# A change to a kernel

A Trainium2 kernel in Tile for eight cores. Each change is traced through the code before it is run; then its result is given, and at the end why.

## The reference

~~~python
import numpy as np
import jax
import jax.numpy as jnp
def _softmax(x, axis=-1):
    return jax.nn.softmax(x, axis=axis)
def _gelu(x):
    return jax.nn.gelu(x, approximate=True)
def _silu(x):
    return jax.nn.silu(x)
def _sigmoid(x):
    return jax.nn.sigmoid(x)
def _layernorm(x, axis=-1, eps=1e-05):
    m = jnp.mean(x, axis=axis, keepdims=True)
    v = jnp.var(x, axis=axis, keepdims=True)
    return (x - m) / jnp.sqrt(v + eps)
def _scatter_add(tgt, idx, src, axis=0):
    return tgt.at[idx].add(src)
def _segment_sum(src, seg, n):
    return jax.ops.segment_sum(src, seg, n)
kernel_name = 'mk_xattn_ffn_d1_seqx_r4_b990bf'
def setup_float32(seed: int=0):
    np.random.seed(seed)
    _w = jnp.asarray
    def _rec_inputs():
        import jax
        import jax.numpy as jnp
        _rk = jax.random.key(0)
        x = -0.000125 + 0.9999 * jax.random.normal(jax.random.fold_in(_rk, 1), (4, 512, 512), jnp.float32)
        _lenS = 512 - jax.random.randint(jax.random.fold_in(_rk, 7), (4,), 0, max(1, 512 // 4) + 1, jnp.int32)
        _lenS2 = 1024 - jax.random.randint(jax.random.fold_in(_rk, 8), (4,), 0, max(1, 1024 // 4) + 1, jnp.int32)
        _ctx_2048P = jax.random.normal(jax.random.fold_in(_rk, 11), (4, 16, 512), jnp.float32)
        _ctx_2048c = jax.random.dirichlet(jax.random.fold_in(_rk, 511), 0.3 * jnp.ones((16,), jnp.float32), (4, 1024))
        _ctx_2048t = jnp.einsum('bsk,bkd->bsd', _ctx_2048c, _ctx_2048P)
        _ctx_2048t = _ctx_2048t * jax.lax.rsqrt(jnp.mean(jnp.square(_ctx_2048t)) + 1e-12) * 0.953939
        ctx_2048 = -1.52775e-05 + 0.999936 * (_ctx_2048t + 0.3 * jax.random.normal(jax.random.fold_in(_rk, 611), (4, 1024, 512), jnp.float32))
        return (x, ctx_2048)
    x, ctx_2048 = _rec_inputs()
    def _L0_xattn_setup():
        import jax, jax.numpy as jnp
        import numpy as np
        EPS = 1e-06
        NUM_HEADS = 16
        def _feature_map(x):
            return jnp.where(x > 0, x + 1.0, jnp.exp(x))
        key = jax.random.key(0)
        ks = jax.random.split(key, 7)
        B, L, S, D = (4, 1024, 1024, 512)
        sc = 1.0 / np.sqrt(D)
        return {'query': jax.random.normal(ks[0], (B, L, D), jnp.float32), 'kv': jax.random.normal(ks[1], (B, S, D), jnp.float32), 'Wq': jax.random.normal(ks[2], (D, D), jnp.float32) * sc, 'Wg': jax.random.normal(ks[3], (D, D), jnp.float32) * sc, 'bg': jnp.ones((D,), jnp.float32), 'Wkv': jax.random.normal(ks[4], (2 * D, D), jnp.float32) * sc, 'Wo': jax.random.normal(ks[5], (D, D), jnp.float32) * sc}
    _L0_xattn_all = _L0_xattn_setup()
    _L0_xattn_in = {k: v for k, v in _L0_xattn_all.items() if k in ('Wq', 'Wg', 'bg', 'Wkv', 'Wo')}
    del _L0_xattn_all
    def _L0_ffn_setup():
        import jax, jax.numpy as jnp
        import numpy as np
        K_TOP = 2
        key = jax.random.key(0)
        k0, k1, k2 = jax.random.split(key, 3)
        B, S, D, E, F = (4, 512, 512, 8, 512)
        x = jax.random.normal(k0, (B, S, D), dtype=jnp.float32)
        Wr = jax.random.normal(k1, (D, E), dtype=jnp.float32) * 0.02
        We = jax.random.normal(k2, (E, D, F), dtype=jnp.float32) * 0.02
        be = jnp.zeros((E, F), dtype=jnp.float32)
        return {'x': x, 'Wr': Wr, 'We': We, 'be': be}
    _L0_ffn_all = _L0_ffn_setup()
    _L0_ffn_in = {k: v for k, v in _L0_ffn_all.items() if k in ('Wr', 'We', 'be')}
    del _L0_ffn_all
    return {'x': x, 'ctx_2048': ctx_2048, 'L0_xattn_Wq': _L0_xattn_in['Wq'], 'L0_xattn_Wg': _L0_xattn_in['Wg'], 'L0_xattn_bg': _L0_xattn_in['bg'], 'L0_xattn_Wkv': _L0_xattn_in['Wkv'], 'L0_xattn_Wo': _L0_xattn_in['Wo'], 'L0_ffn_Wr': _L0_ffn_in['Wr'], 'L0_ffn_We': _L0_ffn_in['We'], 'L0_ffn_be': _L0_ffn_in['be']}
def reference_float32(x, ctx_2048, L0_xattn_Wq, L0_xattn_Wg, L0_xattn_bg, L0_xattn_Wkv, L0_xattn_Wo, L0_ffn_Wr, L0_ffn_We, L0_ffn_be):
    import jax
    import jax.numpy as jnp
    def _L0_xattn_ref(query, kv, Wq, Wg, bg, Wkv, Wo):
        import jax, jax.numpy as jnp
        import numpy as np
        EPS = 1e-06
        NUM_HEADS = 16
        def _feature_map(x):
            return jnp.where(x > 0, x + 1.0, jnp.exp(x))
        B, L, D = query.shape
        S = kv.shape[1]
        H = NUM_HEADS
        hd = D // H
        q = query @ Wq.T
        gate = jax.nn.sigmoid(query @ Wg.T + bg)
        kvp = kv @ Wkv.T
        k, v = jnp.split(kvp, 2, axis=-1)
        q = _feature_map(q.reshape(B, L, H, hd).transpose(0, 2, 1, 3))
        k = _feature_map(k.reshape(B, S, H, hd).transpose(0, 2, 1, 3))
        v = v.reshape(B, S, H, hd).transpose(0, 2, 1, 3)
        kv_summary = jnp.einsum('bhsd,bhse->bhde', k, v)
        k_sum = k.sum(axis=-2)
        z = 1.0 / (jnp.einsum('bhld,bhd->bhl', q, k_sum)[..., None] + EPS)
        attn = jnp.einsum('bhld,bhde->bhle', q, kv_summary) * z
        attn = attn.transpose(0, 2, 1, 3).reshape(B, L, D)
        out = attn * gate @ Wo.T
        return out
    def _L0_ffn_ref(x, Wr, We, be):
        import jax, jax.numpy as jnp
        import numpy as np
        K_TOP = 2
        logits = jnp.einsum('bsd,de->bse', x, Wr)
        w, sel = jax.lax.top_k(logits, K_TOP)
        w = jax.nn.softmax(w, axis=-1)
        E = We.shape[0]
        gate = jnp.einsum('bsk,bske->bse', w, jax.nn.one_hot(sel, E, dtype=w.dtype))
        out = jnp.zeros(x.shape[:2] + (We.shape[2],), dtype=x.dtype)
        for e in range(E):
            out = out + gate[..., e:e + 1] * (jnp.einsum('bsd,df->bsf', x, We[e]) + be[e])
        return out
    x = x + _L0_xattn_ref(_layernorm(x, axis=-1), ctx_2048, L0_xattn_Wq, L0_xattn_Wg, L0_xattn_bg, L0_xattn_Wkv, L0_xattn_Wo)
    x = x + _L0_ffn_ref(_layernorm(x, axis=-1), L0_ffn_Wr, L0_ffn_We, L0_ffn_be)
    return x
_drawn_inputs = setup_float32
def setup_float32(seed=0):
    import zlib
    import numpy as np
    out = dict(_drawn_inputs(seed))
    spreads = {'L0_xattn_bg': (1.0, 0.2), 'L0_ffn_be': (0.0, 0.1)}
    factors = {}
    for name, (base, spread) in spreads.items():
        noise = np.random.default_rng([zlib.crc32(name.encode()), seed]).standard_normal(out[name].shape)
        drawn = base * np.exp(spread * noise) if base else spread * noise
        out[name] = jnp.asarray(drawn.astype(out[name].dtype))
    for name, factor in factors.items():
        out[name] = (out[name] * factor).astype(out[name].dtype)
    return out
def setup_inputs():
    return {k: jnp.asarray(v).astype(jnp.bfloat16) for k, v in setup_float32(0).items()}
def reference(**inputs):
    out = reference_float32(**{k: v.astype(jnp.float32) for k, v in inputs.items()})
    return jax.tree.map(lambda v: v.astype(jnp.bfloat16), out)
~~~

## The kernel

This version passes the check below. Lines that stand in the diff are not repeated here, as marked.

~~~python
import contextlib
from concourse import bass, mybir
from concourse.libnrt import (
    PhysicalAddress,
    get_dma_mask_from_physical,
    logical_to_physical_core_id,
)
BF = mybir.dt.bfloat16
F32 = mybir.dt.float32
AF = mybir.ActivationFunctionType
ALU = mybir.AluOpType
WARM = 20
EPS2_HI = 134.0 * 2.0**-26
def input_shard_spec():
    return {
        "x": (("core_a", "core_b"), "hbm", None),
# ... lines 17 to 23 stand in the diff
    with tc.manual_schedule(engines={ET.PE, ET.Activation, ET.DVE, ET.SP, ET.Pool}):
        _body(tc, ins, outs)
def _body(tc, ins, outs):
    nc = tc.nc
    out = outs[0]
    x, ctx = ins["x"], ins["ctx_2048"]
    Wq, Wg, bg = ins["L0_xattn_Wq"], ins["L0_xattn_Wg"], ins["L0_xattn_bg"]
    Wkv, Wo = ins["L0_xattn_Wkv"], ins["L0_xattn_Wo"]
    Wr, We, be = ins["L0_ffn_Wr"], ins["L0_ffn_We"], ins["L0_ffn_be"]
    groups = [list(range(8))]
    with (
        tc.sbuf_pool(name="const", bufs=1) as cp,
        tc.sbuf_pool(name="work", bufs=2) as wp,
        tc.psum_pool(name="ps", bufs=4) as pp,
        contextlib.ExitStack() as es,
    ):
        def mm_tile(shape, name):
            return pp.tile(shape, F32, tag="mm", bufs=4, name=name)
        def tp_tile(shape, name, dt=BF):
            return pp.tile(shape, dt, tag="tp", bufs=2, name=name)
        ctx_sb = cp.tile([128, 4, 512], BF, name="ctx_sb")
# ... lines 45 to 51 stand in the diff
        bg4 = cp.tile([4, 128], BF, name="bg4")
        def rows(ap):
            return ap.rearrange("(j p) d -> p j d", p=128)
        ctx_r, wkv_r = rows(ctx[0]), rows(Wkv)
        nc.scalar.dma_start(out=ctx_sb[:, 0, :], in_=ctx_r[:, 0, :])
        nc.sync.dma_start(out=wkv_sb[:, 0:2, :], in_=wkv_r[:, 0:2, :])
        nc.sync.dma_start(out=wkv_sb[:, 2:4, :], in_=wkv_r[:, 2:4, :])
        nc.scalar.dma_start(out=ctx_sb[:, 1, :], in_=ctx_r[:, 1, :])
# ... lines 60 to 71 stand in the diff
                tc.add_manual_dep(
                    ld.ins, after.ins.name,
                    mybir.DependencyInfo(mybir.DependencyClass.Sync, mybir.DependencyReason.DATA),
                    reason="the exchange goes first on the DMA engines")
        ident = cp.tile([128, 128], BF, name="ident")
        ones = cp.tile([128, 128], BF, name="ones")
        mhalf = cp.tile([128, 1], F32, name="mhalf")
        nc.vector.memset(ones[:], 1.0)
        nc.vector.memset(mhalf[:], -0.5)
        nc.gpsimd.affine_select(
            out=ident[:], in_=ones[:], compare_op=ALU.is_equal, fill=0.0, base=0,
            pattern=[[-1, 128]], channel_multiplier=1,
        )
        bd = cp.tile([128, 4, 128], BF, name="bd")
        ksc = cp.tile([128, 64], BF, name="ksc")
        nc.vector.memset(bd[:], 0.0)
        nc.vector.memset(ksc[:], 0.0)
# ... lines 89 to 98 stand in the diff
            nc.vector.memset(ep_[:], v)
            eps_parts.append(ep_)
        nc.gpsimd.memset(be_sb[:], 0.0)
        nc.sync.dma_start(out=be_sb[0:8, :], in_=be[:, :])
        sel = cp.tile([16, 8, 128], BF, name="sel")
        nc.gpsimd.tensor_copy(out=sel[:], in_=ident[0:16, 8:16].unsqueeze(2).to_broadcast([16, 8, 128]))
        load_expert(0)
        load_expert(1)
        warm = mm_tile([128, 128], "warm")
        for _ in range(WARM):
            nc.tensor.matmul(warm[:], lhsT=ones[:], rhs=ones[:], start=True, stop=True)
        dve_pid = nc.vector.partition_id()
        def evac(eng, dst, src):
            if eng == "v":
                nc.vector.tensor_copy(out=dst, in_=src)
            else:
                nc.scalar.copy(out=dst, in_=src)
        def transpose_pair(w_nat, ot0, wT, col0):
            ps = pp.tile([128, 4, 256], BF, tag="mm", bufs=4, name="w_ps")
            for o in range(2):
                for dt in range(4):
                    nc.tensor.transpose(
                        ps[:, dt, o * 128 : o * 128 + 128], w_nat[:, ot0 + o, dt * 128 : dt * 128 + 128], ident[:])
            evac("v", wT[:, 0:2, col0 : col0 + 256], ps[:, 0:2, :])
            evac("a", wT[:, 2:4, col0 : col0 + 256], ps[:, 2:4, :])
        def transpose_rows(src, dst, eng):
            ps = tp_tile([128, 4, 128], "tp_ps")
            for dt in range(4):
# ... lines 127 to 133 stand in the diff
            replica_groups=groups, shared_outs=[wall[:], kva[:]] + [a[:] for a in allr], sems=2 + len(chunks)))
        wkT = cp.tile([128, 4, 512], BF, name="wkT")
        wvT = cp.tile([128, 4, 512], BF, name="wvT")
        ctxT = [cp.tile([128, 4, 128], BF, name=f"ctxT{s}") for s in range(4)]
        kvpool = tc.psum_pool(name="kvpool", bufs=1)
        kp_ = kvpool.__enter__()
        kvps = kp_.tile([128, 4, 33], F32, name="kvps")
        def k_mm(s):
            kp = mm_tile([128, 512], "kp")
            for dt in range(4):
                nc.tensor.matmul(kp[:], lhsT=ctxT[s][:, dt, :], rhs=wkT[:, dt, :], start=dt == 0, stop=dt == 3)
            return kp
        def k_exp(kp):
            ek = wp.tile([128, 512], BF, name="ek")
            nc.scalar.activation(ek[:], kp[:], AF.Exp)
            return ek
        def k_ev(kp):
            return k_phi(kp, k_exp(kp))
        def k_phi(kp, ek):
            rk = wp.tile([128, 512], BF, name="rk")
            nc.vector.tensor_scalar(out=rk[:], in0=ek[:], scalar1=1.0, scalar2=None, op0=ALU.min)
            kf = wp.tile([128, 512], BF, name="kf", bufs=4)
            nc.vector.scalar_tensor_tensor(out=kf[:], in0=kp[:], scalar=0.0, in1=rk[:], op0=ALU.max, op1=ALU.add)
            return kf
        def v_tile(s):
            vp = mm_tile([128, 16, 32], "vp")
            for dt in range(4):
                nc.tensor.matmul(vp[:], lhsT=ctxT[s][:, dt, :], rhs=wvT[:, dt, :], start=dt == 0, stop=dt == 3)
            nc.scalar.copy(out=va[s][:, :, 0:32], in_=vp[:])
        def kv_acc(s, kf):
            for g in range(4):
                for j in range(4):
                    h = 4 * g + j
                    nc.tensor.matmul(
                        kvps[32 * j : 32 * j + 32, g, :], lhsT=kf[:, h * 32 : h * 32 + 32], rhs=va[s][:, h, :],
                        start=(s == 0 and g == 0), stop=(s == 3), skip_group_check=True,
                    )
        def stats(src):
            st = wp.tile([128, 6], F32, name="bn_st")
            nc.vector.bn_stats(out=st[:], in_=src)
            mv = wp.tile([128, 2], F32, name="bn_mv")
            nc.vector.bn_aggr(out=mv[:], in_=st[:])
            return mv
        def rstd(mv):
            ve = wp.tile([128, 1], F32, name="bn_ve")
            nc.gpsimd.tensor_scalar_add(ve[:], mv[:, 1:2], 1e-5)
            rs = wp.tile([128, 1], F32, name="bn_rs")
            nc.gpsimd.tensor_tensor(out=rs[:], in0=ve[:], in1=mhalf[:], op=ALU.pow)
            return rs
        transpose_pair(wkv_sb, 0, wkT, 0)
        transpose_rows(ctx_sb[:, 0, :], ctxT[0][:], "a")
        transpose_pair(wkv_sb, 2, wkT, 256)
        transpose_rows(ctx_sb[:, 1, :], ctxT[1][:], "a")
        transpose_pair(wkv_sb, 4, wvT, 0)
        kp0 = k_mm(0)
        transpose_pair(wkv_sb, 6, wvT, 256)
        w1_sb = cp.tile([128, 512], BF, name="w1_sb")
        nc.vector.tensor_copy(out=w1_sb[:], in_=w2_sb[:, bass.ds(dve_pid // 4, 1), :].rearrange("p o f -> p (o f)"))
        kf0 = k_ev(kp0)
        kp1 = k_mm(1)
        ek1 = k_exp(kp1)
        v_tile(0)
        transpose_rows(ctx_sb[:, 2, :], ctxT[2][:], "a")
# ... lines 197 to 226 stand in the diff
        kp3 = k_mm(3)
        ek3 = k_exp(kp3)
        kf2 = k_phi(kp2, ek2)
        xns = []
        for t in range(2):
            xn = wp.tile([128, 512], BF, name="xn")
            nc.vector.tensor_scalar(out=xn[:], in0=x_sb[:, t, :], scalar1=mvs_x[t][:, 0:1], scalar2=rss_x[t][:], op0=ALU.subtract, op1=ALU.mult)
            xns.append(xn)
        v_tile(2)
        kv_acc(1, kf1)
        kf3 = k_phi(kp3, ek3)
# ... lines 238 to 245 stand in the diff
        kvpool.__exit__(None, None, None)
        inc = cc.remote_dma_broadcast_einops(
            kva[:], kvc[:].rearrange("p g e -> p (g e)"), remote_sem=cc.sems[1], repeat="R p f -> S p R f")
        cc.wait_inc(cc.sems[1], inc, acquire=[kva[:]])
# ... lines 250 to 255 stand in the diff
        nc.scalar.mul(bgT[:], bps[:], 0.5)
        qf = cp.tile([128, 4, 256], BF, name="qf")
        th = cp.tile([128, 4, 256], BF, name="th")
        def q_proj(g2):
            qp = mm_tile([128, 2, 256], "qp")
            for gg in range(2):
                g = g2 * 2 + gg
                for dt in range(4):
                    nc.tensor.matmul(qp[:, gg, :], lhsT=wall[:, g, dt * 128 : dt * 128 + 128], rhs=xnT[:, dt, :], start=dt == 0, stop=dt == 3)
            return qp
        def q_exp(qp):
            eq = wp.tile([128, 2, 256], BF, name="eq")
            nc.scalar.activation(eq[:], qp[:], AF.Exp)
            return eq
        def q_phi(g2, qp, eq):
            rq = wp.tile([128, 2, 256], BF, name="rq")
            nc.vector.tensor_scalar(out=rq[:], in0=eq[:], scalar1=1.0, scalar2=None, op0=ALU.min)
            nc.vector.scalar_tensor_tensor(out=qf[:, 2 * g2 : 2 * g2 + 2, :], in0=qp[:], scalar=0.0, in1=rq[:], op0=ALU.max, op1=ALU.add)
        def g_mm(g2, ggs, gp=None):
            gp = gp or mm_tile([128, 2, 256], "gp")
            for gg in ggs:
                for dt in range(4):
                    nc.tensor.matmul(
                        gp[:, gg, :], lhsT=wall[:, 4 + g2 * 2 + gg, dt * 128 : dt * 128 + 128], rhs=xnT[:, dt, :],
                        start=dt == 0, stop=dt == 3)
            return gp
        def g_tanh(g2, gp):
            for gg in range(2):
                g = g2 * 2 + gg
                nc.scalar.activation(th[:, g, :], gp[:, gg, :], AF.Tanh, bias=bgT[:, g : g + 1], scale=0.5)
        def g_proj(g2):
            g_tanh(g2, g_mm(g2, [0, 1]))
        qp0 = q_proj(0)
        qp1 = q_proj(1)
        eq0, eq1 = q_exp(qp0), q_exp(qp1)
        g_proj(0)
        q_phi(0, qp0, eq0)
        kvs = cp.tile([128, 4, 33], BF, name="kvs")
        pair = (dve_pid // 2) * 2
# ... lines 295 to 310 stand in the diff
        agT = [cp.tile([128, 4, 128], BF, name=f"agT{t}") for t in range(2)]
        dn = tp_tile([128, 2, 16], "dn", F32)
        for t in range(2):
            for i, ep_ in enumerate(eps_parts):
                nc.tensor.matmul(dn[:, t, :], lhsT=ones[0:1, :], rhs=ep_[:, 0:16], start=i == 0, stop=False)
            for g in range(4):
                nc.tensor.matmul(dn[:, t, :], lhsT=qf[:, g, t * 128 : t * 128 + 128], rhs=ksc[:, g * 16 : g * 16 + 16], start=False, stop=g == 3)
# ... lines 318 to 324 stand in the diff
                out=zx[t][:].rearrange("p (h e) -> p h e", e=32),
                in_=zr[:, t * 16 : t * 16 + 16].unsqueeze(2).to_broadcast([128, 16, 32]))
        tgs = []
        def att_num(t):
            ts = slice(t * 128, t * 128 + 128)
            num = mm_tile([128, 4, 128], "num")
            for g in range(4):
                nc.tensor.matmul(num[:, g, :], lhsT=bd[:, g, :], rhs=qf[:, g, ts], start=True, stop=True)
            tg = wp.tile([128, 4, 128], F32, name="tg")
# ... lines 334 to 405 stand in the diff
            gt = wp.tile([128, 8], F32, name="gt")
            if t == 0:
                nc.vector.tensor_scalar(out=gt[:], in0=ge[:], scalar1=rsm[:], scalar2=rs[:], op0=ALU.mult, op1=ALU.mult)
            nc.vector.tensor_scalar(out=g16[:, 0:8], in0=ge[:], scalar1=rsm[:], scalar2=None, op0=ALU.mult)
            nc.vector.tensor_scalar(out=g16[:, 8:16], in0=ge[:], scalar1=rsm[:], scalar2=rs[:], op0=ALU.mult, op1=ALU.mult)
            gts[t], gbs[t] = gt, g16
            yield
        def gates_tr(t):
            gtp = tp_tile([16, 128], "gtp")
            nc.tensor.transpose(gtp[:], gbs[t][:], ident[:])
            gT = wp.tile([16, 128], BF, name="gT")
            nc.scalar.copy(out=gT[:], in_=gtp[:])
            gTs[t] = gT
        def bias_acc(t):
            nc.tensor.matmul(ops[t][:], lhsT=gTs[t][:], rhs=be_sb[:], start=False, stop=False, skip_group_check=True)
        gTs, gbcs, gxs = {}, [cp.tile([128, 8, 128], BF, name=f"gbc{t}") for t in range(2)], {}
        def spread(t, h):
            gp = tp_tile([128, 4, 128], "gbp", F32)
            for e in range(4):
                nc.tensor.matmul(gp[:, e, :], lhsT=sel[:, 4 * h + e, :], rhs=gTs[t][:], start=True, stop=True)
            nc.scalar.copy(out=gbcs[t][:, 4 * h : 4 * h + 4, :], in_=gp[:])
        def scale_in(t, e):
            gx = wp.tile([128, 4, 128], BF, name="gx", bufs=12)
            nc.vector.tensor_tensor(
                out=gx[:], in0=x2Ts[t][:], in1=gbcs[t][:, e, :].unsqueeze(1).to_broadcast([128, 4, 128]), op=ALU.mult)
            gxs[t, e] = gx
        def acc_mm(t, e, f0=0, n=512):
            for dt in range(4):
                nc.tensor.matmul(
                    ops[t][:, f0 : f0 + n], lhsT=gxs[t, e][:, dt, :], rhs=we_sb[e][:, dt, f0 : f0 + n],
                    start=False, stop=(e == 7 and dt == 3), skip_group_check=True)
        res = [cp.tile([128, n], BF, name=f"res{c}") for c, (t, f0, n) in enumerate(chunks)]
        chain = []
        def exp_mm(e):
            ep = mm_tile([128, 512], "ep")
            for dt in range(4):
                nc.tensor.matmul(ep[:], lhsT=x2Ts[0][:, dt, :], rhs=we_sb[e][:, dt, :], start=dt == 0, stop=dt == 3)
            return ep
        def exp_evac(e, ep):
            acc = wp.tile([128, 512], F32, name="acc", bufs=3)
            if e == 0:
                nc.vector.tensor_scalar(out=acc[:], in0=ep[:], scalar1=gts[0][:, 0:1], scalar2=None, op0=ALU.mult)
            else:
# ... lines 449 to 510 stand in the diff
            for e in range(8):
                for dt in range(4):
                    nc.tensor.matmul(
                        ep[:], lhsT=gxs[1, e][:, dt, :], rhs=we_sb[e][:, dt, f0 : f0 + n],
                        start=(e == 0 and dt == 0), stop=(e == 7 and dt == 3))
            nc.vector.tensor_tensor(out=res[c][:], in0=ep[:], in1=acc1[:, f0 - 256 : f0 - 256 + n], op=ALU.add)
        for arm in tc.SwitchCoreId([mybir.EngineType.Pool], n=512):
            rank = arm.logical % 8
            root = logical_to_physical_core_id(arm.logical - rank, arm.node_id_4, trn_type="TRN2")
            pa = PhysicalAddress.from_phys(root, node_id=arm.node_id_4)
            if rank:
                mask = get_dma_mask_from_physical(arm.pa.phys, root)
                for c in range(len(chunks)):
                    cc.remote_dma(allr[c][:, rank - 1, :], res[c][:], remote_sem=cc.sems[2 + c],
                                  pid=pa.pnc, routing_id=pa.rid, dma_engine_mask=mask)
            else:
                cc.wait_entry_barrier(synchronizes=[a[:] for a in allr])
                masks = [
                    get_dma_mask_from_physical(
                        logical_to_physical_core_id(arm.logical + r, arm.node_id_4, trn_type="TRN2"), root)
                    for r in range(1, 8)
                ]
                tot = sum(bin(m).count("1") for m in masks)
                for c in range(len(chunks)):
                    cc.wait_inc(cc.sems[2 + c], tot, acquire=[allr[c][:]])
        es.close()
        o_r = out.rearrange("b (h t p) f -> p (b h) t f", h=2, t=2, p=128)
        pid = nc.partition_id()
        with tc.If(pid == 0):
            for c, (t, f0, n) in enumerate(chunks):
                nc.sync.dma_start(out=o_r[:, 0, t, f0 : f0 + n], in_=res[c][:])
                nc.sync.dma_start(out=o_r[:, 1:8, t, f0 : f0 + n], in_=allr[c][:])
        oppool.__exit__(None, None, None)
~~~

## The check

Each version is built for the chip and then run in the instruction-level simulator with its race detector on. The run must end, and the outputs must be finite and agree with the reference within bounds. A version can fail by a data race, a semaphore race, a deadlock, NaN or inf, wrong values, a read of memory that it has not written, or a refusal by the build. The simulator fills memory that was never written with NaN and refuses most reads of bytes that still belong to an earlier tile. Tile gives a tile its slot at its first write; tiles of one tag take their slots in the order in which the code first writes them, while other ready work may be reordered; a deadlock over slots is found when the kernel is built.

## Change 1, to the kernel above

~~~diff
--- before.py
+++ after.py
@@ -17,7 +17,7 @@
         "ctx_2048": (("core_a", "core_b"), "hbm", None),
         "L0_xattn_Wq": (("core_b", "hbm"), None),
         "L0_xattn_Wg": (("core_b", "hbm"), None),
-        "L0_xattn_Wo": (("core_a", "core_b", "hbm"), None),
+        "L0_xattn_Wo": (("core_a", "core_b"), "hbm"),
     }
 def kernel(tc, ins, outs):
     ET = mybir.EngineType
@@ -45,7 +45,7 @@
         wkv_sb = cp.tile([128, 8, 512], BF, name="wkv_sb")
         x_sb = cp.tile([128, 2, 512], BF, name="x_sb")
         w2_sb = cp.tile([128, 2, 512], BF, name="w2_sb")
-        wo_sb = cp.tile([64, 512], BF, name="wo_sb")
+        wo_sb = cp.tile([128, 256], BF, name="wo_sb")
         we_sb = [cp.tile([128, 4, 512], BF, name=f"we_sb{e}") for e in range(8)]
         wr_sb = cp.tile([128, 4, 8], BF, name="wr_sb")
         be_sb = cp.tile([16, 512], BF, name="be_sb")
@@ -60,12 +60,12 @@
         nc.sync.dma_start(out=wkv_sb[:, 4:6, :], in_=wkv_r[:, 4:6, :])
         nc.sync.dma_start(out=wkv_sb[:, 6:8, :], in_=wkv_r[:, 6:8, :])
         nc.sync.dma_start(out=ctx_sb[:, 2:4, :], in_=ctx_r[:, 2:4, :])
+        nc.sync.dma_start(out=wr_sb[:], in_=rows(Wr))
         nc.sync.dma_start(out=w2_sb[:, 0, :], in_=Wq[:, :])
         nc.sync.dma_start(out=w2_sb[:, 1, :], in_=Wg[:, :])
         nc.sync.dma_start(out=wo_sb[:], in_=Wo[:, :])
         nc.sync.dma_start(out=x_sb[:], in_=rows(x[0]))
         nc.sync.dma_start(out=bg4[:], in_=bg.rearrange("(g p) -> g p", p=128))
-        nc.sync.dma_start(out=wr_sb[:], in_=rows(Wr))
         def load_expert(e, after=None):
             ld = nc.sync.dma_start(out=we_sb[e][:], in_=rows(We[e]))
             if after is not None:
@@ -89,10 +89,13 @@
         va = [cp.tile([128, 16, 33], BF, name=f"va{s}") for s in range(4)]
         for s in range(4):
             nc.gpsimd.memset(va[s][:, :, 32:33], 1.0)
-        zero8 = cp.tile([128, 8], F32, name="zero8")
-        nc.vector.memset(zero8[:], 0.0)
-        nmean_w = cp.tile([128, 1], BF, name="nmean_w")
+        nmean_w = cp.tile([128, 128], BF, name="nmean_w")
         nc.vector.memset(nmean_w[:], -1.0 / 512.0)
+        mean_w = cp.tile([128, 1], BF, name="mean_w")
+        nc.vector.memset(mean_w[:], 1.0 / 512.0)
+        wrx = cp.tile([128, 4, 18], BF, name="wrx")
+        nc.vector.memset(wrx[:, :, 8:9], 1.0 / 512.0)
+        nc.vector.memset(wrx[:, :, 17:18], 0.0)
         eps_parts = []
         for i, v in enumerate((EPS2_HI, 2e-6 - EPS2_HI)):
             ep_ = cp.tile([1, 32], BF, name=f"eps_part{i}")
@@ -127,7 +130,7 @@
                 nc.tensor.transpose(ps[:, dt, :], src[:, dt * 128 : dt * 128 + 128], ident[:])
             evac(eng, dst, ps[:])
         chunks = [(0, 0, 512), (1, 0, 256), (1, 256, 128), (1, 384, 128)]
-        wall = cp.tile([128, 8, 772], BF, name="wall")
+        wall = cp.tile([128, 8, 804], BF, name="wall")
         kva = cp.tile([128, 8, 132], BF, name="kva")
         allr = [cp.tile([128, 7, n], BF, name=f"allr{c}") for c, (t, f0, n) in enumerate(chunks)]
         cc = es.enter_context(tc.collective(
@@ -197,30 +200,43 @@
         transpose_rows(ctx_sb[:, 3, :], ctxT[3][:], "v")
         kf1 = k_phi(kp1, ek1)
         v_tile(1)
-        wsend = cp.tile([128, 772], BF, name="wsend")
+        cps = tp_tile([128, 8], "cps", F32)
+        for dt in range(4):
+            nc.tensor.matmul(cps[:], lhsT=nmean_w[:], rhs=wr_sb[:, dt, :], start=dt == 0, stop=dt == 3)
+        wrc = wp.tile([128, 4, 8], F32, name="wrc")
+        nc.vector.tensor_tensor(
+            out=wrc[:], in0=wr_sb[:], in1=cps[:].unsqueeze(1).to_broadcast([128, 4, 8]), op=ALU.add)
+        nc.vector.tensor_copy(out=wrx[:, :, 0:8], in_=wrc[:])
+        nc.vector.tensor_tensor(out=wrx[:, :, 9:17], in0=wrc[:], in1=wrx[:, :, 0:8], op=ALU.subtract)
+        wro = wp.tile([128, 18], BF, name="wro")
+        nc.vector.tensor_copy(
+            out=wro[:], in_=wrx[:, bass.ds(dve_pid // 2, 1), :].rearrange("p o f -> p (o f)"))
+        wsend = cp.tile([128, 804], BF, name="wsend")
         wps = tp_tile([128, 768], "wps")
         for dt in range(4):
             nc.tensor.transpose(
                 wps[:, dt * 128 : dt * 128 + 128],
                 w1_sb[:, dt * 128 : dt * 128 + 128], ident[:])
-        for dt in range(4):
+        for i in range(2):
             nc.tensor.transpose(
-                wps[:, 512 + dt * 64 : 576 + dt * 64], wo_sb[:, dt * 128 : dt * 128 + 128], ident[0:64, 0:64])
-        wms = tp_tile([128, 4], "wms", F32)
-        for dt in range(4):
-            nc.tensor.matmul(
-                wms[:, dt : dt + 1], lhsT=wo_sb[:, dt * 128 : dt * 128 + 128], rhs=nmean_w[0:64, :], start=True, stop=True)
+                wps[:, 512 + i * 128 : 640 + i * 128], wo_sb[:, i * 128 : i * 128 + 128], ident[:])
+        wms = tp_tile([128, 2, 9], "wms", F32)
+        for i in range(2):
+            for k in range(2):
+                nc.tensor.matmul(
+                    wms[:, i, :], lhsT=wo_sb[:, i * 128 : i * 128 + 128], rhs=wro[:, 9 * k : 9 * k + 9],
+                    start=i == 0 and k == 0, stop=k == 1, skip_group_check=True)
         nc.vector.tensor_copy(out=wsend[:, 0:768], in_=wps[:])
-        nc.vector.tensor_copy(out=wsend[:, 768:772], in_=wms[:])
+        nc.vector.tensor_copy(out=wsend[:, 768:804].bitcast(F32), in_=wms[:].rearrange("p i c -> p (i c)"))
         inc = cc.remote_dma_broadcast_einops(wall[:], wsend[:], remote_sem=cc.sems[0], repeat="R p f -> S p R f")
         cc.wait_inc(cc.sems[0], inc, acquire=[wall[:]])
         mvs_x = [stats(x_sb[:, t, :]) for t in range(2)]
         rss_x = [rstd(mv) for mv in mvs_x]
-        nmx8 = []
+        xcs = []
         for t in range(2):
-            nm = wp.tile([128, 1], F32, name=f"nmx8{t}")
-            nc.vector.tensor_scalar(out=nm[:], in0=mvs_x[t][:, 0:1], scalar1=-0.125, scalar2=None, op0=ALU.mult)
-            nmx8.append(nm)
+            xc = wp.tile([128, 512], BF, name="xc")
+            nc.gpsimd.tensor_scalar(out=xc[:], in0=x_sb[:, t, :], scalar1=mvs_x[t][:, 0:1], scalar2=None, op0=ALU.subtract)
+            xcs.append(xc)
         kp2 = k_mm(2)
         ek2 = k_exp(kp2)
         kv_acc(0, kf0)
@@ -238,8 +254,10 @@
         xnT = cp.tile([128, 4, 256], BF, name="xnT")
         transpose_rows(xns[0][:], xnT[:, :, 0:128], "a")
         v_tile(3)
-        transpose_rows(xns[1][:], xnT[:, :, 128:256], "a")
+        transpose_rows(xns[1][:], xnT[:, :, 128:256], "v")
         kv_acc(2, kf2)
+        xT = cp.tile([128, 4, 256], BF, name="xT")
+        transpose_rows(x_sb[:, 0, :], xT[:, :, 0:128], "v")
         kv_acc(3, kf3)
         kvc = cp.tile([128, 4, 33], BF, name="kvc")
         nc.vector.tensor_copy(out=kvc[:], in_=kvps[:])
@@ -250,6 +268,20 @@
         load_expert(2, cc.last_trigger)
         for e in range(3, 8):
             load_expert(e)
+        transpose_rows(x_sb[:, 1, :], xT[:, :, 128:256], "v")
+        ws = cp.tile([128, 4, 9], F32, name="ws")
+        nc.vector.tensor_reduce(
+            out=ws[:].rearrange("p (h i) c -> p h (i c)", i=2),
+            in_=wall[:, :, 768:804].bitcast(F32).rearrange("p (q h) c -> p h c q", h=2), axis=mybir.AxisListType.X, op=ALU.add)
+        wow = cp.tile([128, 4, 18], BF, name="wow")
+        nc.vector.tensor_copy(out=wow[:, :, 0:9], in_=ws[:])
+        nc.vector.tensor_tensor(out=wow[:, :, 9:18], in0=ws[:], in1=wow[:, :, 0:9], op=ALU.subtract)
+        woc = cp.tile([128, 4, 4, 128], BF, name="woc")
+        for g in range(4):
+            h, i = g // 2, g % 2
+            nc.vector.tensor_scalar(
+                out=woc[:, g, :, :], in0=wall[:, h : h + 7 : 2, 512 + i * 128 : 640 + i * 128],
+                scalar1=ws[:, g, 8:9], scalar2=None, op0=ALU.subtract)
         bgT = cp.tile([128, 4], F32, name="bgT")
         bps = tp_tile([128, 4], "bps")
         nc.tensor.transpose(bps[:], bg4[:], ident[0:4, 0:4])
@@ -295,16 +327,19 @@
         nc.vector.tensor_tensor(
             out=kvs[:].rearrange("p g e -> p (g e)"), in0=kva[:, bass.ds(pair, 1), :].rearrange("p o f -> p (o f)"),
             in1=kva[:, bass.ds(pair + 1, 1), :].rearrange("p o f -> p (o f)"), op=ALU.add)
+        for j in range(2, 4):
+            p = slice(32 * j, 32 * j + 32)
+            evac("a", bd[p, :, 32 * j : 32 * j + 32], kvs[p, :, 0:32])
         for j in range(4):
             p = slice(32 * j, 32 * j + 32)
             nc.vector.tensor_scalar(
                 out=ksc[p, j : j + 61 : 20], in0=kvs[p, :, 32:33].rearrange("p g o -> p (g o)"),
                 scalar1=2.0, scalar2=None, op0=ALU.mult)
         q_phi(1, qp1, eq1)
-        for j in range(4):
+        for j in range(2):
             p = slice(32 * j, 32 * j + 32)
-            evac("v" if j < 2 else "a", bd[p, :, 32 * j : 32 * j + 32], kvs[p, :, 0:32])
-        gp1 = g_mm(1, [0])
+            evac("v", bd[p, :, 32 * j : 32 * j + 32], kvs[p, :, 0:32])
+        g_proj(1)
         oppool = tc.psum_pool(name="oppool", bufs=1)
         op_ = oppool.__enter__()
         ops = [op_.tile([128, 512], F32, name=f"op{t}") for t in range(2)]
@@ -318,7 +353,6 @@
         zr = wp.tile([128, 32], BF, name="zr")
         with nc.allow_low_precision("z is a matmul operand"):
             nc.vector.reciprocal(out=zr[:], in_=dn[:].rearrange("p t h -> p (t h)"))
-        g_tanh(1, g_mm(1, [1], gp1))
         zx = [wp.tile([128, 512], BF, name=f"zx{t}") for t in range(2)]
         for t in range(2):
             (nc.vector.tensor_copy, nc.scalar.copy)[t](
@@ -334,72 +368,86 @@
             nc.vector.scalar_tensor_tensor(out=tg[:], in0=th[:, :, ts], scalar=1.0, in1=num[:], op0=ALU.add, op1=ALU.mult)
             tgs.append(tg)
         def att_z(t):
-            nc.tensor.matmul(ops[t][:], lhsT=ident[:], rhs=x_sb[:, t, :], start=True, stop=False, skip_group_check=True)
             zb = mm_tile([128, 4, 128], "zb")
             for g in range(4):
                 nc.tensor.matmul(zb[:, g, :], lhsT=zx[t][:, g * 128 : g * 128 + 128], rhs=ident[:], start=True, stop=True)
             nc.vector.tensor_tensor(out=agT[t][:], in0=tgs[t][:], in1=zb[:], op=ALU.mult)
+        x2ps = [op[:].rearrange("p (o s) -> p o s", s=128) for op in ops]
+        def x_part(t):
+            for o in range(4):
+                nc.tensor.matmul(
+                    x2ps[t][:, o, :], lhsT=xcs[t][:, o * 128 : o * 128 + 128], rhs=ident[:],
+                    start=o == 0, stop=False, skip_group_check=True)
+        x2Ts, lgs, rss, lgps = {}, {}, {}, {}
+        def lg_x(t):
+            lgps[t] = tp_tile([128, 9], "lg", F32)
+            for dt in range(4):
+                for k in range(2):
+                    nc.tensor.matmul(
+                        lgps[t][:], lhsT=xT[:, dt, t * 128 : t * 128 + 128], rhs=wrx[:, dt, 9 * k : 9 * k + 9],
+                        start=dt == 0 and k == 0, stop=False)
+        def lg_a(t):
+            for g in range(4):
+                for k in range(2):
+                    nc.tensor.matmul(
+                        lgps[t][:], lhsT=agT[t][:, g, :], rhs=wow[:, g, 9 * k : 9 * k + 9],
+                        start=False, stop=g == 3 and k == 1)
+            lg = wp.tile([128, 9], F32, name="lgs")
+            nc.vector.tensor_copy(out=lg[:], in_=lgps[t][:])
+            lgs[t] = lg
+        def o_proj(t, eng):
+            for o in range(4):
+                for g in range(4):
+                    nc.tensor.matmul(
+                        x2ps[t][:, o, :], lhsT=woc[:, g, o, :], rhs=agT[t][:, g, :],
+                        start=False, stop=g == 3, skip_group_check=True)
+            x2T = wp.tile([128, 4, 128], BF, name="x2T")
+            evac(eng, x2T[:], x2ps[t])
+            x2Ts[t] = x2T
+        def var(t):
+            sq = wp.tile([128, 4, 128], BF, name="sq")
+            nc.scalar.activation(sq[:], x2Ts[t][:], AF.Square)
+            vps = tp_tile([128, 1], "vps", F32)
+            for o in range(4):
+                nc.tensor.matmul(vps[:], lhsT=sq[:, o, :], rhs=mean_w[:], start=o == 0, stop=o == 3)
+            ve = wp.tile([128, 1], F32, name="bn_ve")
+            nc.vector.tensor_scalar_add(ve[:], vps[:], 1e-5)
+            rs = wp.tile([128, 1], F32, name="bn_rs")
+            nc.gpsimd.tensor_tensor(out=rs[:], in0=ve[:], in1=mhalf[:], op=ALU.pow)
+            rss[t] = rs
+        def residual(t):
+            for o in range(4):
+                nc.tensor.matmul(
+                    ops[t][:, o * 128 : o * 128 + 128], lhsT=x2Ts[t][:, o, :], rhs=ident[:],
+                    start=o == 0, stop=False, skip_group_check=True)
         att_num(0)
+        x_part(0)
         att_z(0)
         att_num(1)
+        x_part(1)
         att_z(1)
-        mvs, rss, hls, x2Ts, loTs, lgs = {}, {}, {}, {}, {}, {}
-        def o_proj(t, gs=range(4)):
-            op = ops[t][:]
-            for g in gs:
-                nc.tensor.matmul(
-                    op.rearrange("p (r o) -> p r o", o=64), lhsT=agT[t][:, g, :],
-                    rhs=wall[:, :, 512 + g * 64 : 576 + g * 64], start=False, stop=g == 3, skip_group_check=True)
-        nmeans = {}
-        def mean(t):
-            mm = tp_tile([128, 8], "mm8", F32)
-            for g in range(4):
-                nc.tensor.matmul(mm[:], lhsT=agT[t][:, g, :], rhs=wall[:, :, 768 + g], start=g == 0, stop=g == 3)
-            nmean = wp.tile([128, 1], F32, name="nmean")
-            junk = wp.tile([128, 8], F32, name="junk8")
-            nc.vector.scalar_tensor_tensor(
-                out=junk[:], in0=mm[:], scalar=nmx8[t][:], in1=zero8[:], op0=ALU.add, op1=ALU.add, accum_out=nmean[:])
-            nmeans[t] = nmean
-        def ln2_hi(t):
-            hi = wp.tile([128, 512], BF, name="hi")
-            nc.scalar.activation(hi[:], ops[t][:], AF.Identity, bias=nmeans[t][:], scale=1.0)
-            hls[t] = hi
-        def ln2_stats(t):
-            mvs[t] = stats(ops[t][:])
-            rss[t] = rstd(mvs[t])
-        def ln2_lo(t):
-            lo = wp.tile([128, 512], BF, name="lo")
-            nc.vector.scalar_tensor_tensor(
-                out=lo[:], in0=ops[t][:], scalar=mvs[t][:, 0:1], in1=hls[t][:], op0=ALU.subtract, op1=ALU.subtract)
-            return lo
-        def x2_tr(t, src, dst, eng):
-            d = wp.tile([128, 4, 128], BF, name=dst)
-            transpose_rows(src[:], d[:], eng)
-            return d
-        def logits(t):
-            lg = tp_tile([128, 8], "lg", F32)
-            for dt in range(4):
-                nc.tensor.matmul(lg[:], lhsT=x2Ts[t][:, dt, :], rhs=wr_sb[:, dt, :], start=dt == 0, stop=False)
-            for dt in range(4):
-                nc.tensor.matmul(lg[:], lhsT=loTs[t][:, dt, :], rhs=wr_sb[:, dt, :], start=False, stop=dt == 3)
-            lgs[t] = lg
+        lg_x(0)
+        lg_x(1)
         gts, gbs = {}, {}
         def router(t):
-            lg, rs = lgs[t], rss[t]
+            lg = lgs[t][:, 0:8]
             m8 = wp.tile([128, 8], F32, name="m8")
-            nc.vector.max(out=m8[:], in_=lg[:])
+            nc.vector.max(out=m8[:], in_=lg)
+            m2 = wp.tile([128, 8], F32, name="m2")
+            nc.vector.memset(m2[:, 2:8], 3.0e38)
+            nc.vector.tensor_copy(out=m2[:, 0:2], in_=m8[:, 0:2])
+            mr = wp.tile([128, 8], F32, name="mr")
+            nc.vector.match_replace(out=mr[:], in_to_replace=m2[:], in_values=lg, imm_value=-3.0e38)
+            yield
+            rs = rss[t]
             nm = wp.tile([128, 1], F32, name="nm")
             nc.vector.tensor_scalar(out=nm[:], in0=m8[:, 0:1], scalar1=rs[:], scalar2=-1.0, op0=ALU.mult, op1=ALU.mult)
             ex = wp.tile([128, 8], F32, name="ex")
-            nc.scalar.activation(ex[:], lg[:], AF.Exp, bias=nm[:], scale=rs[:])
+            nc.scalar.activation(ex[:], lg, AF.Exp, bias=nm[:], scale=rs[:])
             yield
-            nc.vector.memset(m8[:, 2:8], 3.0e38)
-            mr = wp.tile([128, 8], F32, name="mr")
-            nc.vector.match_replace(out=mr[:], in_to_replace=m8[:], in_values=lg[:], imm_value=-3.0e38)
             ge = wp.tile([128, 8], F32, name="ge")
             sm = wp.tile([128, 1], F32, name="sm")
             nc.vector.scalar_tensor_tensor(out=ge[:], in0=mr[:], scalar=-2.9e38, in1=ex[:], op0=ALU.is_lt, op1=ALU.mult, accum_out=sm[:])
-            yield
             rsm = wp.tile([128, 1], F32, name="rsm")
             nc.vector.reciprocal(out=rsm[:], in_=sm[:])
             g16 = wp.tile([128, 16], BF, name="g16")
@@ -449,62 +497,55 @@
                 nc.vector.scalar_tensor_tensor(
                     out=acc[:], in0=ep[:], scalar=gts[0][:, e : e + 1], in1=chain[-1][:], op0=ALU.mult, op1=ALU.add)
             chain.append(acc)
-        mean(0)
-        o_proj(0)
-        ln2_hi(0)
-        mean(1)
-        o_proj(1, [0, 1])
-        x2Ts[0] = x2_tr(0, hls[0], "x2T", "a")
-        o_proj(1, [2, 3])
-        ln2_hi(1)
-        ln2_stats(0)
-        lo0 = ln2_lo(0)
+        lg_a(0)
+        o_proj(0, "a")
+        lg_a(1)
+        r0, r1 = router(0), router(1)
+        next(r0)
+        o_proj(1, "a")
         ep0 = exp_mm(0)
-        ln2_stats(1)
-        lo1 = ln2_lo(1)
-        loTs[0] = x2_tr(0, lo0, "loT", "a")
-        x2Ts[1] = x2_tr(1, hls[1], "x2T", "a")
+        next(r1)
+        var(0)
+        residual(0)
+        next(r0)
         ep1 = exp_mm(1)
-        logits(0)
-        loTs[1] = x2_tr(1, lo1, "loT", "a")
-        r0, r1 = router(0), router(1)
-        for _ in range(3):
-            next(r0)
+        var(1)
+        next(r0)
+        residual(1)
+        next(r1)
         ep2 = exp_mm(2)
-        logits(1)
         exp_evac(0, ep0)
-        ep3 = exp_mm(3)
         gates_tr(0)
         next(r1)
+        ep3 = exp_mm(3)
         bias_acc(0)
         spread(0, 1)
         exp_evac(1, ep1)
-        next(r1)
         ep4 = exp_mm(4)
         scale_in(0, 5)
-        next(r1)
         scale_in(0, 6)
         scale_in(0, 7)
         exp_evac(2, ep2)
         exp_evac(3, ep3)
         exp_evac(4, ep4)
+        gates_tr(1)
         acc_mm(0, 5)
-        gates_tr(1)
         acc_mm(0, 6)
         bias_acc(1)
         spread(1, 0)
         spread(1, 1)
         acc_mm(0, 7)
         acc1 = wp.tile([128, 256], F32, name="acc1")
-        nc.scalar.copy(out=acc1[:], in_=ops[1][:, 256:512])
+        nc.scalar.activation(acc1[:], ops[1][:, 256:512], AF.Identity, bias=lgs[1][:, 8:9], scale=1.0)
         for e in range(4):
             scale_in(1, e)
-        nc.vector.tensor_tensor(out=res[0][:], in0=ops[0][:], in1=chain[-1][:], op=ALU.add)
+        nc.vector.scalar_tensor_tensor(
+            out=res[0][:], in0=ops[0][:], scalar=lgs[0][:, 8:9], in1=chain[-1][:], op0=ALU.add, op1=ALU.add)
         for e in range(4, 8):
             scale_in(1, e)
         for e in range(8):
             acc_mm(1, e, 0, 256)
-        nc.vector.tensor_copy(out=res[1][:], in_=ops[1][:, 0:256])
+        nc.vector.tensor_scalar(out=res[1][:], in0=ops[1][:, 0:256], scalar1=lgs[1][:, 8:9], scalar2=None, op0=ALU.add)
         for c in range(2, len(chunks)):
             _, f0, n = chunks[c]
             ep = mm_tile([128, n], "epl")
~~~

### Trace

1. The hunks, in order.
 - Spec: `Wo` shards become 128 rows by 256 columns.
 - `wo_sb` is resized and the `wr_sb` load moves earlier.
 - `zero8` goes. `nmean_w` widens. `mean_w` and `wrx` arrive.
 - `wall` and `wsend` grow to 804 columns.
 - `cps`, `wrc`, `wro` and a new `wms` (tag tp) are added. `xcs` replaces `nmx8`.
 - `xT` transposes use tag tp. `ws`, `wow` and `woc` are built from `wall`.
 - The `bd` copies are reordered, and `g_proj(1)` is joined.
 - The LN2 chain becomes `x_part`, `lg_x`, `lg_a`, `o_proj`, `var` and `residual`.
 - `router` is restaged, and the final evacuations add `lgs[t][:, 8:9]`.

2. Do the shard indices agree? `x` puts batch on (core_a, core_b) and sequence on hbm, and `pair = (dve_pid // 2) * 2` groups cores by batch, so q = pid//2 and h = pid%2. The `Wo` shard on core 2q+h is rows 128q..128q+127, columns 256h..256h+255, which fits `wo_sb` [128, 256]. `wro` takes `wrx[:, bass.ds(dve_pid // 2, 1), :]`. With `rows(Wr)` as `(j p) d -> p j d`, j = q names the same 128 output features. The contraction rows match.

3. `wrx` writers: column 8 and column 17 by memset, 0:8 by the copy, 9:17 by the subtraction. All 18 are written before `wro` reads, on the same engine under Tile's tracking. `cps` is −1/512 summed over four K-tiles, giving minus the column mean on every partition, so `wrc` is the centred router weight. 1/512 is exact in bf16, hence a zero low part.

4. `wms` accumulation: four matmuls into one bank, `start` only at i=0, k=0. That clears the bits of the whole bank. At i=0, k=1 the first nine columns add. At i=1, k=0 columns 9..17 have clear bits and overwrite; k=1 adds. The Trainium skill (PSUM) gives exactly that use of one first flag for disjoint columns. Good.

5. Does the F32 payload survive? `wsend[:, 768:804].bitcast(F32)` is 36 bf16, so 18 floats, at byte 1536. A `wall` row is 1608 bytes, a multiple of 4, so every rank's piece begins aligned if the tile does. `wms` has 2×9 = 18 values. Reading back, `p (q h) c -> p h c q` gives [128, 2, 18, 4] reduced over q to [128, 2, 18], which is `ws` viewed as `p h (i c)` with g = 2h+i. Four partial sums over q complete the 512 rows.

6. `woc`: g=0 takes ranks 0,2,4,6; g=3 has h=1, i=1 and takes `1:8:2`, ranks 1,3,5,7, columns 640:768. Each slice is [128, 4, 128], the output index being (q, row). `ws[:, g, 8:9]` is the mean over outputs per input feature. Subtracting it centres the projection. The wps writes fill 512..767, so nothing there is unwritten.

7. Tag tp, two slots: ctx3's tile, `cps`, `wps`, `wms`. `wps` follows the ctx3 evacuation; `wms` needs the slot of `cps`, released by `wrc`. On VectorE `wrc`, the copies and `wro` come before the `wsend` copies, so PE's `wms` is not behind a copy that waits on it. Later: `bps`, `dn`, `lg` 0, `lg` 1, `vps` 0, `vps` 1, `gtp`. Both `lg` tiles stay open from `lg_x` to `lg_a`, with no other tp tile between. `dn` is read into `zr` beforehand. `vps` 0 takes `lg` 0's slot after its copy. No circle.

8. Tag mm, four slots: qp0, qp1, gp0, gp1, then num0, zb0, num1, zb1, then ep0..ep4. `q_phi(1)` precedes `g_proj(1)`, and its inputs do not depend on gp1. ep4 needs ep0's slot, and `exp_evac(0, ep0)` is written before ep3. It needs `gts[0]`, set by the third `next(r0)`, already issued. PSUM banks: 4+2+2 = 8, with `kvpool` exited before `oppool`.

9. `ops[t]` is used twice. `x_part` with start at o=0 clears the bank; o=1..3 overwrite; `o_proj` adds to set bits. `x_part` multiplies `xc` as stationary by `ident`, giving features by tokens, the same layout as `woc[:, g, o, :]` against `agT`. Could `residual` overwrite the bank before `x2T` is read? Both touch the tile, so Tile makes PE wait for the ScalarE read. `residual` transposes back to tokens by features, again one start; `bias_acc` and `acc_mm` then add.

10. Mean restored? `lg` column 8 sums x/512 from uncentred `xT` plus `agT` against `wow` column 8, so it is the mean of x2. `res[0]`, `res[1]` and `acc1` each add it; chunks 2 and 3 go through `acc1`. No chunk lacks it. The logits use x against centred weights, equal to centred x2 against `Wr`, with `rs` applied in the exponential.

11. Router stages: r0 is advanced after `lg_a(1)`, after `residual(0)`, and after `var(1)`; r1 after ep0, after `residual(1)`, after `gates_tr(0)`. `rs = rss[t]` is first read in stage two, after `var(t)` set it. `m2` columns 0:2 and 2:8 are both written before `match_replace`, and `m8` keeps its maximum intact for `nm`. Two-slot tags (`m8`, `lgs`, `x2T`, `sq`, `xc`) carry t=0 and t=1 only. The third `next` reaches the last `yield`, so no StopIteration.

12. Engine orders in the tail. ScalarE: x2T0, x2T1, sq0, ex0, sq1, ex1. PE: projection 1, ep0, vps0, residual 0, ep1, vps1, residual 1. Pool's pow takes `ve` from VectorE. Each wait points to an earlier item. GpSimd's `xc` reads SBUF only, so its lack of PSUM access is not touched; `vps` is read by VectorE.

13. Is precision lost? `x2T` is centred x2 rounded to bf16, and the residual uses it, adding one rounding to an output that is bf16 anyway. Selection uses high and low weight parts with exact bf16 x, so the ranking does not depend on the rounded `x2T`. Squares rounded to bf16 average over 512 terms, a negligible shift of the variance.

14. The moved `bd` copies write disjoint 32-partition blocks from `kvs`, after its VectorE write, and `att_num` reads `bd` later. The removed names `zero8`, `nmx8` and `hls` lose their visible readers in the same diff.

15. Forecast: the riskiest access is the reuse of `ops[t]` by `residual` after `x2T`, closed by the tracked read in `evac(eng, x2T[:], x2ps[t])` and by `start=o == 0`. The bitcast payload closes by its even offsets. No fault was met in the printed lines; the left-out lines leave a little doubt. The version should pass.

Verdict before the run: it passes the check (chance of passing: 85 in 100).

### Result

The version produced NaN or inf.

~~~text
concourse.bass_interp.WorkerFailure: Worker process crashed during simulation: 3 (exit code 1), 8 (exit code 1)
Worker 3 raised bass_rust.NonfiniteError: wsend_326 has 5 nan elements, 0.004858519900497513%
(The other workers' errors are in this exception's `raised`, and on stderr.)
~~~

## Trying a fix

Worker 3 reports `wsend_326` with 5 NaN elements, 0.00486 percent: 5 of 128 × 804 bf16 elements. Workers 3 and 8 crashed; only 3's text is printed. Change 1 copies `wms` into `wsend[:, 768:804].bitcast(F32)`, but `remote_dma_broadcast_einops` takes `wsend[:]` as bf16. Each finite float becomes two bf16 elements, and the one from its low bits is NaN when its bits 7 to 14 are all set and bits 0 to 6 are not all zero. The 2304 low halves make five plausible. Step 5 checked only alignment. The repair can send finite bf16 numbers while keeping precision: a rounded part and its remainder fit the same 36 columns. The receiver must sum both over q. No other printed bitcast exists.

~~~diff
--- before.py
+++ after.py
@@ -228,5 +228,7 @@
                     start=i == 0 and k == 0, stop=k == 1, skip_group_check=True)
         nc.vector.tensor_copy(out=wsend[:, 0:768], in_=wps[:])
-        nc.vector.tensor_copy(out=wsend[:, 768:804].bitcast(F32), in_=wms[:].rearrange("p i c -> p (i c)"))
+        nc.vector.tensor_copy(out=wsend[:, 768:786], in_=wms[:].rearrange("p i c -> p (i c)"))
+        nc.vector.tensor_tensor(
+            out=wsend[:, 786:804], in0=wms[:].rearrange("p i c -> p (i c)"), in1=wsend[:, 768:786], op=ALU.subtract)
         inc = cc.remote_dma_broadcast_einops(wall[:], wsend[:], remote_sem=cc.sems[0], repeat="R p f -> S p R f")
         cc.wait_inc(cc.sems[0], inc, acquire=[wall[:]])
@@ -271,7 +273,10 @@
         transpose_rows(x_sb[:, 1, :], xT[:, :, 128:256], "v")
         ws = cp.tile([128, 4, 9], F32, name="ws")
+        wsp = cp.tile([128, 2, 36], F32, name="wsp")
         nc.vector.tensor_reduce(
-            out=ws[:].rearrange("p (h i) c -> p h (i c)", i=2),
-            in_=wall[:, :, 768:804].bitcast(F32).rearrange("p (q h) c -> p h c q", h=2), axis=mybir.AxisListType.X, op=ALU.add)
+            out=wsp[:],
+            in_=wall[:, :, 768:804].rearrange("p (q h) c -> p h c q", h=2), axis=mybir.AxisListType.X, op=ALU.add)
+        nc.vector.tensor_tensor(
+            out=ws[:].rearrange("p (h i) c -> p h (i c)", i=2), in0=wsp[:, :, 0:18], in1=wsp[:, :, 18:36], op=ALU.add)
         wow = cp.tile([128, 4, 18], BF, name="wow")
         nc.vector.tensor_copy(out=wow[:, :, 0:9], in_=ws[:])
~~~

Every column of `wsend` now holds a finite bf16 value, and 18 + 18 columns keep the width at 804 and the counts unchanged. The two parts carry about 16 significant bits, like the split in `wow`, and `agT` is bf16 anyway. `wsp` adds 288 bytes per partition, and the reduction keeps its rank. VectorE makes two more operations without a new wait cycle. The remaining risk is a later fault that the early crash hid, such as wrong values in the restaged router. Chance of passing: 85 in 100.

The patched version passed the check.

The run confirms that finite bf16 parts end the error and that the values stay within bounds; the patched version was not run on a chip. The patch removes what the check objected to; it does not mend a wrong value, since the bytes sent before still held the finite fp32 sums. It gives up the exact fp32 payload, about 16 bits remaining. Two statements are false. "No other printed bitcast exists": `wall[:, :, 768:804].bitcast(F32)` did, and the patch removes it. "Step 5 checked only alignment": it also checked the count of 18 and the reduction's layout.

## Why change 1 failed

The rule comes from the message: the payload is judged as bf16, the dtype of the view `wsend[:]` through which the send reads it, although every float in it can be finite. The message names no instruction; the check likely fires at the send. The old kernel's `wsend[:, 768:772]` was an ordinary conversion to bf16, so no raw low half was ever an element of the tile.

On a chip the copy moves bytes and `wall[:, :, 768:804].bitcast(F32)` restores the floats, so only the checker objects (not run).

The trace in hindsight. Step 5 went wrong. It asked "Does the F32 payload survive?" and tested alignment, the count of 18 and the reduction's layout. All three hold. It assumed that sound bytes are enough and never asked what the low halves are as elements of the bf16 view `wsend[:]` that the send reads. The printed check says that NaN or inf is a failure, and the send reads `wsend[:]`, declared `BF`, without a bitcast. Writing one fp32 sum as two 16-bit words would have shown an arbitrary low word, with roughly one random word in 258 being a NaN pattern. With 18 such words on each of 128 partitions of every core, a hit was to be expected.

Step 15 then closed the payload "by its even offsets", repeating the gap.

Step 7's later list for tag tp is also incomplete: it omits the `transpose_rows` tiles of `xns` and `x_sb`, and `gbp` from `spread`. That has no part in this failure.

To carry over. When a change packs fp32 values by `bitcast` into a tile declared bf16, and an instruction or a DMA reads them without a bitcast, check the low halves as bf16 numbers, since this simulator's check for NaN or inf judges an operand in the dtype of the view through which it is read.
